# A change to a kernel

A Trainium2 kernel in raw Bass. Each change is traced through the code before it is run; then its result is given, and at the end why.

## The inputs

The reference program's inputs, by name, type and shape:

~~~text
x: float32 [16, 128, 128]
cond_1024: float32 [16, 128]
L0_cond_Wx: float32 [128, 512]
L0_cond_Wh: float32 [128, 512]
L0_cond_b: float32 [512]
L0_attn_W_theta: float32 [32, 128]
L0_attn_W_phi: float32 [32, 128]
L0_attn_W_g: float32 [128, 128]
L0_cond2_Wx: float32 [128, 512]
L0_cond2_Wh: float32 [128, 512]
L0_cond2_b: float32 [512]
L0_ffn_W1: float32 [128, 512]
L0_ffn_b1: float32 [512]
L0_ffn_W2: float32 [512, 128]
L0_ffn_b2: float32 [128]
~~~

## The kernel

This version passes the check below. Parts that the changes do not touch are left out, as marked.

~~~python
import math
from contextlib import ExitStack
import concourse.bass as bass
from concourse import mybir
def build(nc, x, cond, l1_wx, l1_wh, l1_b, w_theta, w_phi, w_g,
          l2_wx, l2_wh, l2_b, f_w1, f_b1, f_w2, f_b2, out):
    f32 = mybir.dt.float32
    bf16 = mybir.dt.bfloat16
    f16 = mybir.dt.float16
    ALU = mybir.AluOpType
    ACT = mybir.ActivationFunctionType
    NB, T, D = x.shape
    H = D
    LAT = w_theta.shape[0]
    P = 128
    CH = P // NB
    NCH = T // CH
    ITER = NCH // 2
    STEPS = 2 * CH
    NJ = f_w1.shape[1] // P
    WARM1 = [0, 0, 0, 0, 1, 3, 1, 3]
    WARM2 = [1, 1, 0, 1, 1, 1, 1, 1]
    GI, GF, GO, GG = range(4)
    GATES = [GF, GG, GI, GO]
    GINNER = [GG, GI]
    SC_OUT = 1.0 / math.sqrt(D)
    Z_UNIT = 2.0 ** 10
# ... lines 28 to 31 left out
    with ctx:
        def sb(name, shape, dt=f32):
            return ctx.enter_context(nc.sbuf_tensor(name, shape, dt))
        def ps(name):
            return ctx.enter_context(nc.psum_tensor(name, [P, 512], f32))
        def sem(name):
            return ctx.enter_context(nc.semaphore(name))
        x_rows = sb("x_rows", [P, 2, D])
        xT = sb("xT", [P, NCH + 1, P])
        x2T = sb("x2T", [P, NCH + 1, P])
# ... lines 42 to 58 left out
        scale = [sb(f"scale{n}", [P, 4]) for n in (1, 2)]
# ... lines 60 to 66 left out
        proj = sb("proj", [P, 2, D])
# ... lines 68 to 71 left out
        fgate = sb("fgate", [P, NB])
        ogate = sb("ogate", [P, NB])
        scan = sb("scan", [P, 98])
        h_hi = sb("h_hi", [P, STEPS, NB], f16)
        h_lo = sb("h_lo", [P, STEPS, NB], f16)
        warm = sb("warm", [P, 1])
        warm_w = sb("warm_w", [P, P], bf16)
# ... lines 79 to 85 stand in the diff
        proj_at = sb("proj_at", [P, D])
        queries = sb("queries", [P, 2 * P])
        batch_of = sb("batch_of", [NB, P])
        same_batch = sb("same_batch", [P, 2 * P])
        scores = sb("scores", [P, 2 * P])
        p_batch = sb("p_batch", [P, NB, D])
        relu = sb("relu", [P, NJ, P])
        y_sb = sb("y_sb", [P, 2, D])
        gibank = [ps("gibank0"), ps("gibank1")]
        fobank = [ps("fobank0"), ps("fobank1")]
        cell = ps("cell")
        bankU, bankV, bankY = ps("bankU"), ps("bankV"), ps("bankY")
        c_scan, tanhc = cell[:, 0:3 * NB], cell[:, 3 * NB:4 * NB]
        c_psum = c_scan.rearrange("p (b k) -> p b k", k=3)[:, :, 2]
        scan_mul, scan_add = scan[:, 0:3 * NB], scan[:, 3 * NB + 1:6 * NB + 1]
        gi_slots = scan[:, 2:6 * NB + 2].rearrange("p (g b k) -> p g b k", g=2, k=3)[:, :, :, 0]
        fc_slots = scan_add.rearrange("p (b k) -> p b k", k=3)[:, :, 2]
# ... lines 103 to 107 left out
        xT_kept = sem("xT_kept")
# ... lines 109 to 115 left out
        wx_ready = sem("wx_ready")
        wh_ready = sem("wh_ready")
        bias_ready = sem("bias_ready")
        wx1_loaded = sem("wx1_loaded")
        wh1_loaded = sem("wh1_loaded")
        bias1_loaded = sem("bias1_loaded")
        bias2_cleared = sem("bias2_cleared")
        set2_ready = sem("set2_ready")
        h0_kept = sem("h0_kept")
        rows_kept = sem("rows_kept")
        f_ready = [sem("f_ready1"), sem("f_ready2")]
        gi_ready = [sem("gi_ready1"), sem("gi_ready2")]
        o_ready = [sem("o_ready1"), sem("o_ready2")]
# ... lines 129 to 135 stand in the diff
        units_set = sem("units_set")
        ring_cleared = sem("ring_cleared")
        o_done = [sem("o_done1"), sem("o_done2")]
        c_ready = [sem("c_ready1"), sem("c_ready2")]
# ... lines 140 to 143 left out
        hist_done = sem("hist_done")
        rows_ready = sem("rows_ready")
        rows_moved = [sem("rows_moved0"), sem("rows_moved1")]
        outer_ready = sem("outer_ready")
        p_kept = sem("p_kept")
# ... lines 149 to 155 left out
        rows0_kept = sem("rows0_kept")
        early_attn_ready = sem("early_attn_ready")
        x2_first = sem("x2_first")
        x2_done = sem("x2_done")
        xin_loaded = [sem("xin_loaded0"), sem("xin_loaded1")]
        xres_loaded = [sem("xres_loaded0"), sem("xres_loaded1")]
        x2_projected = sem("x2_projected")
        hidden_ready = sem("hidden_ready")
# ... lines 164 to 183 left out
        def rest_of_first(g):
            nc.vector.scalar_tensor_tensor(out=part(0, 1, g), in0=wh[0][:, gate_cols(g)], scalar=w_unit(0),
                                           in1=part(0, 0, g), op0=ALU.mult, op1=ALU.subtract
                                           ).then_inc(parts_ready[0], 1)
# ... lines 188 to 196 stand in the diff
        def _(sp):
            sp.dma_start(x_rows[:, 0, :], x_ctb[0]).then_inc(rows_loaded[0], 16)
            sp.dma_start(cond_rows[:], cond).then_inc(cond_loaded, 16)
            sp.wait_ge(bias1_cleared, 1)
            sp.dma_start(bias[0][0:1, :], l1_b.unsqueeze(0)).then_inc(bias1_loaded, 16)
            sp.dma_start(x_rows[:, 1, :], x_ctb[1]).then_inc(rows_loaded[1], 16)
# ... lines 203 to 209 stand in the diff
                    sp.wait_ge(x_transposed, c + 1)
                    sp.dma_start(x_rows[:, c % 2, :], x_ctb[min(c + 2, NCH - 1)]).then_inc(rows_loaded[c % 2], 16)
                if c >= 1:
                    move_rows(c - 1, c % 2)
            move_rows(NCH - 1, 0)
            sp.sem_inc(y_stored[0], 16)
            sp.sem_inc(y_stored[1], 32)
# ... lines 217 to 223 stand in the diff
                sp.dma_start(xres[:, half:half + 1, :], x2T[:, bass.ds(c, 1), :]).then_inc(xres_loaded[half], 16)
                sp.wait_ge(x2_projected, c)
                sp.dma_start(xin[:, 1 - half:2 - half, :], x2T[:, bass.ds(c + 1, 1), :]
                             ).then_inc(xin_loaded[1 - half], 16)
            def store(c, slot, count):
                sp.wait_ge(y_copied, count + 1)
                sp.dma_start(out_tb[c], y_sb[:, slot, :]).then_inc(y_stored[slot], 16)
            sp.dma_start(xres[:, 1, :], x2T[:, 1, :]).then_inc(xres_loaded[1], 16)
            store(0, 0, 2)
            with sp.Fori(1, ITER) as i:
                bring(i, 0)
                c1 = sp.snap(i * 2 - 1)
                sp.wait_ge(y_copied, c1 + 3)
# ... lines 237 to 240 left out
                sp.wait_ge(y_copied, c2 + 3)
# ... lines 242 to 244 left out
            for slot in range(2):
                sp.wait_ge(y_stored[slot], 16 * (NCH // 2 + 1 + slot))
        @block.gpsimd
        def _(pool):
# ... lines 249 to 262 left out
            pool.dma_start(w1[:], f_w1).then_inc(weights2_loaded, 16)
            pool.dma_start(w2[:], f_w2.rearrange("(j p) d -> p j d", p=P)).then_inc(weights2_loaded, 16)
            pool.dma_start(b1[:], f_b1.rearrange("(j p) -> p j", p=P),
# ... lines 266 to 272 stand in the diff
            def gate_out(p, g):
                if g in (GF, GO):
                    c0 = P * (g == GO)
                    return fobank[p][:, c0:c0 + P]
                return gibank[p][:, 0:2 * P].rearrange("p (t g b) -> p t g b", g=2, b=NB)[:, :, GINNER.index(g), :]
            def step_out(p, t, g):
                if g in (GF, GO):
                    c0 = P * (g == GO) + NB * t
                    return fobank[p][:, c0:c0 + NB]
                c0 = (2 * t + GINNER.index(g)) * NB
# ... lines 283 to 292 stand in the diff
            def keep_warm(bank, n):
                for _ in range(n):
                    nc.tensor.matmul(bank[:, :], warm_w[:], warm_x[:], start=True, stop=True)
            def initial(layer, g):
                return nc.tensor.matmul(step_out(0, 0, g), wh[layer][:, gate_cols(g)], h0[:], start=False,
                                        stop=True, skip_group_check=True)
            def add_zeros(n):
                for _ in range(n):
                    nc.tensor.matmul(bankV[:, :], zeros[:, 0:P], warm_x[:], start=False, stop=True,
                                     skip_group_check=True)
# ... lines 303 to 309 stand in the diff
                        for part in range(2):
                            last = nc.tensor.matmul(step_out(p, t, g), wh_parts[layer][:, part, gate_cols(g)],
                                                    h[:, (s - 1) % STEPS, :],
                                                    start=False, stop=True, skip_group_check=True)
                    return last
                pe.wait_ge(h_ready[layer], count)
                nc.tensor.matmul(step_out(p, t, GF), whf[layer][:], ring[:, (s - 1) % STEPS, :],
                                 start=False, stop=True, skip_group_check=True).then_inc(f_ready[layer], 1)
                pe.wait_ge(hi_ready[layer], count)
# ... lines 319 to 324 stand in the diff
                pe.wait_ge(f_done[layer], count + 1)
                passes(h_hi, [GO])
                passes(h_lo, [GO]).then_inc(o_ready[layer], 1)
            first_two = hist[:, 0:2, :].rearrange("p c n -> p (c n)")
            pe.wait_ge(consts_ready, 1)
            keep_warm(bankV, 6)
            pe.wait_ge(ident_ready, 2)
            pe.wait_ge(rows_loaded[0], 16)
# ... lines 333 to 365 stand in the diff
            nc.tensor.transpose(bankY[:, P:2 * P], wg_rows[:], ident[:]).then_inc(proj_ready, 1)
            pe.wait_ge(ring_cleared, 2)
            def row_products(half, bank):
                nc.tensor.matmul(bank[:, 0:2 * D], ring[:, CH * half:CH * half + CH, :].rearrange("p t b -> p (t b)"),
                                 proj[:].rearrange("p a n -> p (a n)"), start=True, stop=True).then_inc(rows_ready, 1)
            def score_products(c0, keys, q0, n):
                return nc.tensor.matmul(bankY[:, 2 * P + c0:2 * P + c0 + n], keys, queries[:, q0:q0 + n],
                                        start=True, stop=True)
# ... lines 374 to 393 stand in the diff
                                     ).then_inc(queries_ready, 1)
                if t == 4:
                    pe.wait_ge(queries_kept, i * 2 + (p + 1))
# ... lines 397 to 403 stand in the diff
                if t == 6:
                    pe.wait_ge(scores_kept, i * 2 + (p + 1))
                    early_attention(rows[:, p, D:2 * D], 0, 0, 2 * P)
                if s == 5 and first:
                    pe.wait_ge(scale_made[1], 5)
                keep_warm(bankU, WARM1[t])
            for s in range(STEPS):
                if s == 1:
                    pe.wait_ge(parts_ready[0], 4)
                if s > 0:
                    step(0, s, s, o_parts=PARTS[0] if s == 1 else None)
# ... lines 415 to 465 stand in the diff
                                        ring[:, CH * half:CH * half + CH, :].rearrange("p t b -> p (t b)"),
                                        start=True, stop=True)
            def ffn_down(j):
                return nc.tensor.matmul(bankY[:, 0:D], relu[:, j, :], w2[:, j, :], start=False, stop=(j == NJ - 1))
            def residual(x2):
# ... lines 471 to 527 stand in the diff
                    step(1, s, i * STEPS + s)
                    c = i * 2 + p
                    if t == 0:
                        for j in range(2):
                            ffn_up(1 - p, j)
                    if t == 1:
                        for j in range(2, 4):
                            last = ffn_up(1 - p, j)
                        last.then_inc(hidden_ready, 1)
# ... lines 537 to 550 left out
                    if t in (2, 3, 6, 7):
                        g = {2: GF, 3: GG, 6: GI, 7: GO}[t]
                        bias_gate(1, 1 - p, g)
                        last = project_gate(1, 1 - p, g, xin[:, 1 - p, :])
                    if t == 7:
                        last.then_inc(x2_projected, 1)
                    keep_warm(bankV, WARM2[t])
            pe.wait_ge(xres_loaded[1], 16 * (ITER + 1))
            pe.wait_ge(y_copied, NCH + 1)
            residual(xres[:, 1, :])
            pe.wait_ge(hi_ready[1], T)
            for j in range(NJ):
                ffn_up(1, j, UP_BANKS[j]).then_inc(hidden_ready, 1)
            for j in range(NJ):
# ... lines 565 to 568 left out
                last = ffn_down(j)
            last.then_inc(y_ready, 1)
        @block.scalar
        def _(act):
            act.dma_start(wh[0][:], l1_wh).then_inc(wh1_loaded, 16)
            act.dma_start(wx[0][:], l1_wx).then_inc(wx1_loaded, 16)
# ... lines 575 to 577 left out
            nc.scalar.mul(xT[:, 0, :], bankU[:, 0:P], Z_UNIT).then_inc(xT_kept, 1)
            act.wait_ge(cond_transposed, 1)
            nc.scalar.mul(h0[:], bankY[:, 0:NB], Z_UNIT).then_inc(h0_kept, 1)
# ... lines 581 to 585 left out
            def keep_proj(k):
# ... lines 587 to 591 left out
                else:
                    nc.scalar.mul(proj_at[:], bankY[:, 2 * P:3 * P], pair_back(0)).then_inc(rows_kept, 1)
            def set_layer2(s):
                if s == 4:
                    act.wait_ge(weights2_loaded, 96)
                    nc.scalar.mul(wx[1][:, 0:3 * H], wx[1][:, 0:3 * H], Z_UNIT).then_inc(set2_ready, 1)
                if s == 5:
                    nc.scalar.mul(wx[1][:, gate_cols(GG)], wx[1][:, gate_cols(GG)], 2.0 * Z_UNIT).then_inc(set2_ready, 1)
                    nc.scalar.mul(bias[1][:, gate_cols(GG)], bias[1][:, gate_cols(GG)], 2.0).then_inc(set2_ready, 1)
                if s == 6:
                    act.wait_ge(scale_made[1], 2)
                    nc.scalar.mul(wh[1][:, gate_cols(GG)], wh[1][:, gate_cols(GG)], 2.0).then_inc(set2_ready, 1)
                if s == 12:
                    act.wait_ge(scale_made[1], SCALED + 2)
                    act.wait_ge(set2_ready, SET2 - 1)
                    high_parts(1)
                if s == 13:
                    nc.scalar.mul(wh_rest[:], wh[1][:], w_unit(1)).then_inc(parts_ready[1], 1)
                if s == 14:
# ... lines 611 to 622 stand in the diff
                    high_parts(0)
                act.wait_ge(gi_ready[layer], n1)
                nc.scalar.activation(gi_slots,
                                     gibank[p][:, 2 * NB * t:2 * NB * (t + 1)].rearrange("p (g b) -> p g b", g=2),
                                     ACT.Tanh, scale=0.5 / Z_UNIT).then_inc(scan_inputs[layer], 1)
                act.wait_ge(o_ready[layer], n1)
                nc.scalar.activation(ogate[:], fobank[p][:, P + NB * t:P + NB * t + NB],
                                     ACT.Sigmoid, scale=1.0 / Z_UNIT).then_inc(o_done[layer], 1)
                act.wait_ge(c_ready[layer], n1)
                nc.scalar.activation(tanhc, c_psum, ACT.Tanh,
                                     scale=0.5).then_inc(h_inputs[layer], 1)
            def keep_rows(slot, i, c, bank=bankY):
# ... lines 635 to 655 stand in the diff
            with act.Fori(1, ITER) as i:
# ... lines 657 to 673 stand in the diff
            for j in (1, 3):
                act.wait_ge(hidden_ready, NCH + 1 + j)
                nc.scalar.activation(relu[:, j, :], UP_BANKS[j][:, P * j:P * j + P], ACT.Relu,
                                     bias=b1[:, j:j + 1]).then_inc(relu_act_done, 1)
        @block.vector
        def _(dve):
            nc.vector.memset(warm_w[:], 1.0)
            nc.vector.memset(warm_x[:], 1.0).then_inc(consts_ready, 1)
            nc.vector.memset(bias[0][:], 0.0).then_inc(bias1_cleared, 1)
            nc.vector.memset(ones[:], Z_UNIT)
            nc.vector.memset(zeros[:], 0.0).then_inc(consts_ready, 1)
            nc.vector.memset(ring[:, CH:STEPS, :], 0.0).then_inc(ring_cleared, 1)
            nc.vector.memset(hist[:, 0:2, :], 0.0).then_inc(ring_cleared, 1)
# ... lines 687 to 689 left out
            dve.wait_ge(ident_ready, 2)
            nc.vector.tensor_copy(batch_of[:].rearrange("p (t b) -> p t b", b=NB),
                                  ident[0:NB, 0:NB].unsqueeze(1).broadcast_to([NB, CH, NB])).then_inc(batch_ready, 1)
# ... lines 693 to 699 stand in the diff
                                        apply_absolute_value=True).then_inc(scale_made[layer], 1)
            def spread_most(layer, made):
                dve.wait_ge(scale_made[layer], made)
                nc.vector.tensor_scalar(w_diag[:], ident[:], w_most[layer][:], 1.0 / Z_UNIT, ALU.mult,
                                        ALU.mult).then_inc(scale_made[layer], 1)
# ... lines 705 to 719 left out
            def units_of(layer, made):
                nc.vector.tensor_scalar(scale[layer][:, 0:1], w_pow[:], 2.0 ** 5 / W_LOW, None,
                                        ALU.mult).then_inc(scale_made[layer], 1)
                dve.wait_ge(scale_made[layer], made)
                nc.vector.tensor_scalar(scale[layer][:, 1:3], units[:], w_inv[:], None,
                                        ALU.mult).then_inc(scale_made[layer], 1)
            def fills_of(layer, made):
                dve.wait_ge(scale_made[layer], made)
                nc.vector.tensor_scalar(unit_fill[layer][:], ones[:, 0:NB], h_unit(layer), 1.0 / Z_UNIT,
                                        ALU.mult, ALU.mult).then_inc(scale_made[layer], 1)
                nc.vector.tensor_scalar(scale[layer][:, 3:4], h_back(layer), h_back(layer), SC_OUT,
                                        ALU.mult, ALU.mult).then_inc(scale_made[layer], 1)
            dve.wait_ge(units_set, 3)
            dve.wait_ge(bias1_loaded, 16)
            nc.vector.tensor_scalar(bias[0][:, gate_cols(GG)], bias[0][:, gate_cols(GG)], 2.0, None,
                                    ALU.mult).then_inc(bias_ready, 1)
            most_of(w_most[0][:], slice(0, 4 * H), 0, wh1_loaded)
            spread_most(0, 1)
            nc.vector.tensor_scalar(wh[0][:, gate_cols(GG)], wh[0][:, gate_cols(GG)], 2.0, None,
                                    ALU.mult).then_inc(wh_ready, 1)
            dve.wait_ge(wx1_loaded, 16)
            nc.vector.tensor_scalar(wx[0][:, gate_cols(GG)], wx[0][:, gate_cols(GG)], 2.0, None,
                                    ALU.mult).then_inc(wx_ready, 1)
# ... lines 743 to 746 left out
            fills_of(0, 8)
            nc.vector.tensor_scalar(whf[0][:], wh[0][:, gate_cols(GF)], w_unit(0), None,
                                    ALU.mult).then_inc(parts_ready[0], 1)
# ... lines 750 to 768 stand in the diff
                nc.vector.tensor_tensor(out=h_hi[:, s, :], in0=tanhc, in1=ogate_h[:],
                                        op=ALU.mult).then_inc(hi_ready[layer], 1)
                dve.wait_ge(hi_ready[layer], n1)
                nc.vector.tensor_tensor(out=h_lo[:, s, :], in0=ring[:, s, :], in1=h_hi[:, s, :],
                                        op=ALU.subtract).then_inc(lo_ready[layer], 1)
                if first:
                    rest_of_first(GO)
            def keep_scores(n):
                nc.vector.tensor_tensor(out=scores[:, 0:n], in0=bankY[:, 2 * P:2 * P + n], in1=same_batch[:, 0:n],
                                        op=ALU.mult).then_inc(scores_kept, 1)
            def early_x2(c):
                dve.wait_ge(early_attn_ready, c + 1)
                nc.vector.scalar_tensor_tensor(out=x2T[:, c, :], in0=xT[:, c, :], scalar=1.0 / Z_UNIT,
                                               in1=bankV[:, P * c:P * c + P], op0=ALU.mult, op1=ALU.add
                                               ).then_inc(x2_first, 1)
            def beside1(i, s):
                p, t = s // CH, s % CH
                if t == 5:
# ... lines 787 to 802 stand in the diff
                if s == 2:
                    most_of(w_halves[:, 1:2], slice(2 * H, 4 * H), 1, wh2_loaded)
                if s == 3:
# ... lines 806 to 823 left out
            with dve.Fori(1, ITER) as i:
                for s in range(STEPS):
                    step(0, s, i * STEPS + s)
                    beside1(i, s)
# ... lines 828 to 842 stand in the diff
            dve.sem_inc(y_copied, 2)
            dve.sem_inc(relu_done, 4)
            def relu_block(j, bank=bankU):
# ... lines 846 to 859 stand in the diff
                    relu_block(1)
                if s == 13:
                    relu_block(2)
# ... lines 863 to 868 left out
            with dve.Fori(1, ITER) as i:
                for s in range(STEPS):
# ... lines 871 to 873 left out
                    if t == 2:
                        dve.wait_ge(hidden_ready, c + 1)
# ... lines 876 to 885 left out
            for j in (0, 2):
                dve.wait_ge(hidden_ready, NCH + 1 + j)
                relu_block(j, UP_BANKS[j])
            dve.wait_ge(y_stored[1], 16 * ITER + 16)
            dve.wait_ge(y_ready, NCH + 1)
            nc.vector.tensor_tensor(out=y_sb[:, 1, :], in0=bankY[:, 0:D], in1=b2[:], op=ALU.add).then_inc(y_copied, 1)
# ... lines 892 to 909 left out
~~~

## The check

Each version is built for the chip and then run in the instruction-level simulator with its race detector on. The run must end, and the outputs must be finite and agree with the reference within bounds. A version can fail by a data race, a semaphore race, a deadlock, NaN or inf, wrong values, a read of memory that it has not written, or a refusal by the build. The simulator fills memory that was never written with NaN and refuses most reads of bytes that still belong to an earlier tile.

## Change 1, to the kernel above

~~~diff
--- before.py
+++ after.py
@@ -79,7 +79,8 @@
         warm_x = sb("warm_x", [P, 512], bf16)
         zeros = sb("zeros", [P, 2 * P], bf16)
         ring = sb("ring", [P, STEPS, NB])
-        hist = sb("hist", [P, NCH, P])
+        hist = sb("hist", [P, 2, P])
+        hist_late = sb("hist_late", [P, NB, T - STEPS])
         rows = sb("rows", [P, 2, 2 * D])
         rows_t = sb("rows_t", [P, NB, 2 * D])
         rows0 = sb("rows0", [P, D])
@@ -129,7 +130,6 @@
         f_done = [sem("f_done1"), sem("f_done2")]
         scan_inputs = [sem("scan_inputs1"), sem("scan_inputs2")]
         h_inputs = [sem("h_inputs1"), sem("h_inputs2")]
-        c_cleared = sem("c_cleared")
         scale_made = [sem("scale_made1"), sem("scale_made2")]
         top_ready = [sem("top_ready1"), sem("top_ready2")]
         wh2_loaded = sem("wh2_loaded")
@@ -188,9 +188,6 @@
         PARTS = [2 + 3, 3 + 2]
         SCALED = 10
         SET2 = 1 + 2 + 1 + 1 + 1
-        def clear_c(layer):
-            nc.vector.memset(c_psum, 0.0).then_inc(c_cleared, 1)
-            nc.vector.wait_ge(c_cleared, layer + 1)
         def at(eng, value):
             return value if isinstance(value, int) else eng.snap(value)
         @block.sync
@@ -203,7 +200,7 @@
             sp.sem_inc(rows_moved[0], 32)
             sp.sem_inc(rows_moved[1], 16)
             def move_rows(c, slot):
-                sp.wait_ge(rows_kept, c + 3)
+                sp.wait_ge(rows_kept, c + 3 + (c == NCH - 1))
                 sp.dma_start(rows_t[c * CH:(c + 1) * CH, :, :], rows[:, slot, :]).then_inc(rows_moved[slot], 16)
             for c in range(NCH):
                 if c < NCH - 1:
@@ -217,7 +214,7 @@
             for slot in range(2):
                 sp.sem_inc(xres_loaded[slot], 16)
                 sp.sem_inc(xin_loaded[slot], 16)
-            sp.wait_ge(x2_done, NB // 4)
+            sp.wait_ge(x2_done, NB // 2)
             def bring(i, half):
                 c = i * 2 + half
                 sp.wait_ge(y_ready, c)
@@ -266,7 +263,6 @@
                            allow_slow_non_contiguous=True).then_inc(weights2_loaded, 16)
             pool.dma_start(b2[:], f_b2.unsqueeze(0).broadcast_to([P, D])).then_inc(weights2_loaded, 16)
             nc.gpsimd.memset(x2T[:, NCH, :], 0.0).then_inc(set2_ready, 1)
-        OUTER_BANKS = [bankU, bankY]
         UP_BANKS = [bankU, cell, gibank[0], fobank[0]]
         @block.tensor
         def _(pe):
@@ -283,10 +279,11 @@
                 return gibank[p][:, c0:c0 + NB]
             def moving(tile, g):
                 return tile if g in (GF, GO) else tile.rearrange("p (t b) -> p t b", b=NB)
-            def bias_gate(layer, p, g):
+            def bias_gate(layer, p, g, start=None):
                 return nc.tensor.matmul(gate_out(p, g), bias[layer][:, gate_cols(g)],
                                         moving(ones[:, :], g),
-                                        start=g in (GF, GG), stop=False, skip_group_check=True)
+                                        start=g in (GF, GG) if start is None else start,
+                                        stop=False, skip_group_check=True)
             def project_gate(layer, p, g, tile):
                 return nc.tensor.matmul(gate_out(p, g), wx[layer][:, gate_cols(g)], moving(tile, g),
                                         start=False, stop=False, skip_group_check=True)
@@ -303,7 +300,7 @@
             def top_product(layer, out, made=2):
                 pe.wait_ge(scale_made[layer], made)
                 nc.tensor.matmul(out, ones[:], w_diag[:], start=True, stop=True).then_inc(top_ready[layer], 1)
-            def step(layer, s, count, filler=1, o_parts=None):
+            def step(layer, s, count, filler=1, o_parts=None, between=None):
                 p, t = s // CH, s % CH
                 def passes(h, gs):
                     for g in gs:
@@ -319,6 +316,8 @@
                 passes(h_hi, [GG, GI])
                 pe.wait_ge(lo_ready[layer], count)
                 passes(h_lo, [GG, GI]).then_inc(gi_ready[layer], 1)
+                if between:
+                    between()
                 add_zeros(filler)
                 if o_parts:
                     pe.wait_ge(parts_ready[layer], o_parts)
@@ -333,33 +332,31 @@
             nc.tensor.transpose(bankU[:, 0:P], x_rows[:, 0, :], ident[:]).then_inc(x_transposed, 1)
             pe.wait_ge(cond_loaded, 16)
             nc.tensor.transpose(bankY[:, 0:NB], cond_rows[:], ident[0:NB, 0:NB]).then_inc(cond_transposed, 1)
+            pe.wait_ge(bias_ready, 1)
+            bias_gate(0, 0, GG)
+            pe.wait_ge(wh1_loaded, 16)
+            pe.wait_ge(h0_kept, 1)
+            bias_gate(0, 0, GI)
+            initial(0, GI)
+            top_product(0, gibank[1][:, 0:P])
+            pe.wait_ge(wh_ready, 1)
+            initial(0, GG)
+            pe.wait_ge(xT_kept, 1)
+            pe.wait_ge(wx1_loaded, 16)
+            project_gate(0, 0, GI, xT[:, 0, :])
+            pe.wait_ge(wx_ready, 1)
+            project_gate(0, 0, GG, xT[:, 0, :]).then_inc(gi_ready[0], 1)
+            bias_gate(0, 0, GO, start=True)
+            initial(0, GO)
+            project_gate(0, 0, GO, xT[:, 0, :]).then_inc(o_ready[0], 1)
             pe.wait_ge(batch_ready, 1)
             nc.tensor.matmul(fobank[1][:, 0:P], batch_of[:], batch_of[:], start=True, stop=True
                              ).then_inc(cond_transposed, 1)
             pe.wait_ge(consts_ready, 2)
-            pe.wait_ge(bias1_loaded, 16)
-            bias_gate(0, 0, GF)
-            pe.wait_ge(wh1_loaded, 16)
-            pe.wait_ge(h0_kept, 1)
-            initial(0, GF)
-            pe.wait_ge(bias_ready, 1)
-            bias_gate(0, 0, GG)
-            top_product(0, gibank[1][:, 0:P])
-            pe.wait_ge(xT_kept, 1)
-            pe.wait_ge(wx1_loaded, 16)
+            nc.tensor.matmul(bankV[:, :], zeros[:, 0:P], warm_x[:], start=True, stop=True, skip_group_check=True)
+            pe.wait_ge(o_done[0], 1)
+            bias_gate(0, 0, GF, start=False)
             project_gate(0, 0, GF, xT[:, 0, :]).then_inc(f_ready[0], 1)
-            bias_gate(0, 0, GI)
-            initial(0, GI)
-            project_gate(0, 0, GI, xT[:, 0, :])
-            pe.wait_ge(wh_ready, 1)
-            initial(0, GG)
-            pe.wait_ge(wx_ready, 1)
-            project_gate(0, 0, GG, xT[:, 0, :]).then_inc(gi_ready[0], 1)
-            nc.tensor.matmul(bankV[:, :], zeros[:, 0:P], warm_x[:], start=True, stop=True, skip_group_check=True)
-            pe.wait_ge(f_done[0], 1)
-            bias_gate(0, 0, GO)
-            initial(0, GO)
-            project_gate(0, 0, GO, xT[:, 0, :]).then_inc(o_ready[0], 1)
             pe.wait_ge(attn_w_loaded, 48)
             nc.tensor.matmul(bankY[:, 0:P], wtp[:, 1, :], wtp[:, 0, :], start=True, stop=True)
             nc.tensor.matmul(bankY[:, 2 * P:3 * P], wtp[:, 0, :], wtp[:, 1, :], start=True, stop=True)
@@ -374,20 +371,20 @@
             def early_attention(values, c0, q0, n):
                 return nc.tensor.matmul(bankV[:, q0:q0 + n], values, scores[:, c0:c0 + n],
                                         start=False, stop=True, skip_group_check=True)
-            def beside1(i, s, first=False):
+            def beside1(i, s, first=False, last=False):
                 p, t = s // CH, s % CH
                 if t == 0:
                     pe.wait_ge(rows_loaded[1 - p], i * 16 + 16 * (p + 1))
                     nc.tensor.transpose(bankU[:, 0:P], x_rows[:, 1 - p, :], ident[:]).then_inc(x_transposed, 1)
                 if s == 2 and first:
                     pe.wait_ge(rows_kept, 1)
-                    row_products(1, bankY)
+                    pe.sem_inc(rows_ready, 1)
                 if t == 0 and not (first and s == 0):
                     pe.wait_ge(rows_kept, i * 2 + (p + 1))
                     row_products(1 - p, bankY)
                 if t in (0, 1):
                     for g in (GATES[0:1], GATES[1:])[t]:
-                        bias_gate(0, 1 - p, g)
+                        bias_gate(int(last), 1 - p, g)
                 if t == 2:
                     pe.wait_ge(xT_kept, i * 2 + (p + 2))
                     nc.tensor.matmul(bankU[:, 0:2 * P], proj_at[:], first_two, start=True, stop=True
@@ -397,7 +394,10 @@
                     pe.wait_ge(rows_kept, i * 2 + (p + 2))
                     score_products(0, ring[:, CH * (1 - p):CH * (2 - p), :].rearrange("p t b -> p (t b)"), 0, 2 * P
                                    ).then_inc(scores_ready, 1)
-                if t in (2, 3):
+                if t == 3 and last:
+                    for g in GATES[1:]:
+                        initial(1, g)
+                if t in (2, 3) and not last:
                     rhs = xT[:, bass.ds(i * 2 + (p + 1), 1), :].rearrange("p c n -> p (c n)")
                     for g in (GATES[0:1], GATES[1:])[t - 2]:
                         project_gate(0, 1 - p, g, rhs)
@@ -415,51 +415,65 @@
                 beside1(0, s, first=True)
                 if s == 4:
                     top_product(1, bankU[:, 2 * P:3 * P], 4)
-            with pe.Fori(1, ITER) as i:
+            with pe.Fori(1, ITER - 1) as i:
                 for s in range(STEPS):
                     step(0, s, i * STEPS + s)
                     beside1(i, s)
-            pe.wait_ge(set2_ready, SET2)
-            for g in GATES:
-                bias_gate(1, 0, g)
+            for s in range(STEPS):
+                if s == CH:
+                    pe.wait_ge(set2_ready, SET2)
+                step(0, s, (ITER - 1) * STEPS + s)
+                beside1(ITER - 1, s, last=s >= CH)
             last_keys = ring[:, CH:STEPS, :].rearrange("p t b -> p (t b)")
             pe.wait_ge(h_ready[0], T)
             score_products(0, last_keys, 0, P).then_inc(scores_ready, 1)
-            row_products(1, bankU)
-            for g in GATES:
-                initial(1, g)
+            nc.tensor.matmul(bankU[:, D:2 * D], last_keys, proj[:, 1, :], start=True, stop=True
+                             ).then_inc(rows_ready, 1)
+            nc.tensor.matmul(fobank[1][:, 0:D], last_keys, proj[:, 0, :], start=True, stop=True).then_inc(rows_ready, 1)
+            for g in GINNER:
+                bias_gate(1, 1, g)
             pe.wait_ge(scores_kept, NCH + 1)
             pe.wait_ge(rows_kept, NCH + 2)
             early_attention(rows[:, 0, D:2 * D], 0, 0, P).then_inc(early_attn_ready, 1)
+            pe.wait_ge(rows_kept, NCH + 3)
+            for g in (GF, GO):
+                bias_gate(1, 1, g)
             pe.wait_ge(x2_first, 1)
-            project_gate(1, 0, GF, x2T[:, 0, :]).then_inc(f_ready[1], 1)
             project_gate(1, 0, GG, x2T[:, 0, :])
             project_gate(1, 0, GI, x2T[:, 0, :]).then_inc(gi_ready[1], 1)
-            pe.wait_ge(f_done[1], 1)
+            project_gate(1, 0, GF, x2T[:, 0, :]).then_inc(f_ready[1], 1)
             project_gate(1, 0, GO, x2T[:, 0, :]).then_inc(o_ready[1], 1)
             pe.sem_inc(x2_projected, 1)
             pe.wait_ge(parts_ready[1], PARTS[1])
             def outer_pair(q):
-                if q >= 2:
-                    pe.wait_ge(p_kept, q - 1)
+                if q >= 1:
+                    pe.wait_ge(p_kept, q)
                 for k in range(2):
-                    last = nc.tensor.matmul(OUTER_BANKS[q % len(OUTER_BANKS)][:, P * k:P * k + P],
+                    last = nc.tensor.matmul(bankU[:, P * k:P * k + P],
                                             rows_t[:, 2 * q + k, 0:D], rows_t[:, 2 * q + k, D:2 * D],
                                             start=True, stop=True)
                 last.then_inc(outer_ready, 1)
-            hist_b = hist[:, 2:NCH, :].rearrange("p c (t b) -> p b (c t)", b=NB)
             LATE = T - STEPS
-            def attend_quad(q):
-                pe.wait_ge(p_kept, 2 * q + 2)
+            def attend_pair(q):
+                pe.wait_ge(p_kept, q + 1)
                 if q >= 2:
                     pe.wait_ge(x2_done, q - 1)
-                elif q == 1:
-                    pe.wait_ge(p_kept, NB // 2)
-                for k in range(4):
+                for k in range(2):
                     last = nc.tensor.matmul((bankV, bankY)[q % 2][:, LATE * k:LATE * k + LATE],
-                                            p_batch[:, 4 * q + k, :],
-                                            hist_b[:, 4 * q + k, :], start=True, stop=True)
+                                            p_batch[:, 2 * q + k, :],
+                                            hist_late[:, 2 * q + k, :], start=True, stop=True)
                 last.then_inc(late_attn_ready, 1)
+            def between_passes(s):
+                def work():
+                    if s == 4:
+                        pe.wait_ge(x2_first, 2)
+                    if 4 <= s < CH:
+                        last = project_gate(1, 1, GATES[s - 4], x2T[:, 1, :])
+                        if s == CH - 1:
+                            last.then_inc(x2_projected, 1)
+                    if CH <= s < CH + 4:
+                        bias_gate(1, 0, GATES[s - CH])
+                return work
             def ffn_up(half, j, bank=bankU):
                 return nc.tensor.matmul(bank[:, P * j:P * j + P],
                                         w1[:, j * P:j * P + P],
@@ -471,57 +485,49 @@
                 return nc.tensor.matmul(bankY[:, 0:D], x2, ident[:], start=True, stop=False)
             for s in range(STEPS):
                 if s > 0:
-                    step(1, s, s, filler=0)
+                    step(1, s, s, filler=int(s < 4 or s > 12), between=between_passes(s))
                 if s == 0:
                     nc.tensor.matmul(bankU[:, 0:D], hist[:, 0, :], proj[:, 1, :], start=True, stop=True
                                      ).then_inc(rows0_ready, 1)
                     score_products(0, last_keys, P, P)
                     score_products(P, hist[:, 0, :], P, P).then_inc(scores_ready, 1)
+                if s == 2:
+                    pe.wait_ge(rows_moved[1], 16 * (ITER + 1))
+                    pe.wait_ge(rows_moved[0], 16 * (ITER + 2))
+                if 2 <= s < 2 + NB // 2:
+                    outer_pair(s - 2)
                 if s == 1:
-                    for g in GATES:
-                        bias_gate(1, 1, g)
-                if s == 2:
+                    pe.wait_ge(rows0_kept, 1)
                     pe.wait_ge(scores_kept, NCH + 2)
-                    pe.wait_ge(rows0_kept, 1)
                     early_attention(rows[:, 0, D:2 * D], 0, P, P)
                     early_attention(rows0[:], P, P, P).then_inc(early_attn_ready, 1)
-                    keep_warm(bankU, 1)
-                if s == 3:
-                    pe.wait_ge(rows_moved[1], 16 * (ITER + 1))
-                    pe.wait_ge(rows_moved[0], 16 * (ITER + 2))
-                if s in (3, 4, 5, 6):
-                    outer_pair(2 * s - 6)
-                    outer_pair(2 * s - 5)
                 if s == 4:
                     pe.wait_ge(x2_first, 2)
-                if s in (4, 5, 6, 7):
-                    last = project_gate(1, 1, GATES[s - 4], x2T[:, 1, :])
-                if s == 7:
-                    last.then_inc(x2_projected, 1)
-                if s in (7, 8, 9, 10):
-                    attend_quad(s - 7)
-                if s in (8, 9, 10, 11):
-                    bias_gate(1, 0, GATES[s - 8])
-                if s == 11:
-                    for j in range(NJ):
+                if 4 <= s < 4 + NB // 2:
+                    attend_pair(s - 4)
+                if s in (10, 11):
+                    if s == 10:
+                        pe.wait_ge(p_kept, NB // 2)
+                    for j in (2 * s - 20, 2 * s - 19):
                         last = ffn_up(0, j)
-                    last.then_inc(hidden_ready, 2)
-                if s == 12:
-                    pe.wait_ge(x2_done, NB // 4)
-                    residual(x2T[:, 0, :])
+                    if s == 11:
+                        last.then_inc(hidden_ready, 2)
+                if s == 13:
+                    pe.wait_ge(x2_done, NB // 2)
                     for g in GATES:
                         last = project_gate(1, 0, g, x2T[:, 2, :])
                     last.then_inc(x2_projected, 1)
-                if s == 13:
+                if s == 14:
+                    residual(x2T[:, 0, :])
                     pe.wait_ge(relu_done, 4 + 2)
                     ffn_down(0)
                     ffn_down(1)
-                if s == 14:
+                if s == 15:
                     pe.wait_ge(relu_done, 4 + 4)
                     ffn_down(2)
                     ffn_down(3).then_inc(y_ready, 2)
-                if s >= 13:
-                    keep_warm(bankV, 1 + 2 * (s == 15))
+                if s >= 14 or s == 12:
+                    keep_warm(bankV, 1 + (s == 12))
             with pe.Fori(1, ITER) as i:
                 for s in range(STEPS):
                     p, t = s // CH, s % CH
@@ -611,12 +617,15 @@
                     nc.scalar.mul(whf[1][:], wh[1][:, gate_cols(GF)], w_unit(1)).then_inc(parts_ready[1], 1)
                 if s == 15:
                     nc.scalar.mul(w1[:], w1[:], h_back(1)).then_inc(set2_ready, 1)
-            def step(layer, s, n, first=False):
+            def step(layer, s, n, first=False, opening=False):
                 p, t = s // CH, s % CH
                 n1 = n + 1
-                act.wait_ge(f_ready[layer], n1)
-                nc.scalar.activation(fgate[:], fobank[p][:, NB * t:NB * t + NB],
-                                     ACT.Sigmoid, scale=1.0 / Z_UNIT).then_inc(f_done[layer], 1)
+                if opening:
+                    act.sem_inc(f_done[layer], 1)
+                else:
+                    act.wait_ge(f_ready[layer], n1)
+                    nc.scalar.activation(fgate[:], fobank[p][:, NB * t:NB * t + NB],
+                                         ACT.Sigmoid, scale=1.0 / Z_UNIT).then_inc(f_done[layer], 1)
                 if first:
                     act.wait_ge(wh_ready, 1)
                     act.wait_ge(scale_made[0], SCALED - 2)
@@ -635,21 +644,23 @@
                 act.wait_ge(rows_moved[slot], i * 16 + 16)
                 act.wait_ge(rows_ready, c + 1)
                 nc.scalar.copy(rows[:, slot, :], bank[:, 0:2 * D]).then_inc(rows_kept, 1)
-            def beside1(i, s):
+            def beside1(i, s, first=False):
                 p, t = s // CH, s % CH
                 if t == 1:
                     c = at(act, i * 2 + (p + 1))
                     act.wait_ge(x_transposed, i * 2 + (p + 2))
                     nc.scalar.mul(xT[:, bass.ds(c, 1), :].rearrange("p c n -> p (c n)"),
                                   bankU[:, 0:P], Z_UNIT).then_inc(xT_kept, 1)
-                if t == 2:
+                if t == 2 and s == 2 and first:
+                    nc.scalar.copy(rows[:, 0, :], zeros[:]).then_inc(rows_kept, 1)
+                elif t == 2:
                     keep_rows(p, i, i * 2 + p)
                 if t == 3:
                     act.wait_ge(queries_ready, i * 2 + (p + 1))
                     nc.scalar.copy(queries[:], bankU[:, 0:2 * P]).then_inc(queries_kept, 1)
             for s in range(STEPS):
-                step(0, s, s, first=s == 0)
-                beside1(0, s)
+                step(0, s, s, first=s == 0, opening=s == 0)
+                beside1(0, s, first=True)
                 if s < 2:
                     keep_proj(s)
                 set_layer2(s)
@@ -657,17 +668,21 @@
                 for s in range(STEPS):
                     step(0, s, i * STEPS + s)
                     beside1(i, s)
-            keep_rows(0, ITER, NCH, bankU)
+            act.wait_ge(rows_moved[0], ITER * 16 + 16)
+            act.wait_ge(rows_ready, NCH + 1)
+            nc.scalar.copy(rows[:, 0, D:2 * D], bankU[:, D:2 * D]).then_inc(rows_kept, 1)
+            act.wait_ge(rows_ready, NCH + 2)
+            nc.scalar.copy(rows[:, 0, 0:D], fobank[1][:, 0:D]).then_inc(rows_kept, 1)
             for s in range(STEPS):
-                step(1, s, s)
+                step(1, s, s, opening=s == 0)
                 if s == 0:
                     act.wait_ge(rows0_ready, 1)
                     nc.scalar.copy(rows0[:], bankU[:, 0:D]).then_inc(rows0_kept, 1)
-                if s in (3, 4, 5, 6):
-                    for q in (2 * s - 6, 2 * s - 5):
-                        act.wait_ge(outer_ready, q + 1)
-                        nc.scalar.copy(p_batch[:, 2 * q:2 * q + 2, :].rearrange("p a n -> p (a n)"),
-                                       OUTER_BANKS[q % 2][:, 0:2 * D]).then_inc(p_kept, 1)
+                if 2 <= s < 2 + NB // 2:
+                    q = s - 2
+                    act.wait_ge(outer_ready, q + 1)
+                    nc.scalar.copy(p_batch[:, 2 * q:2 * q + 2, :].rearrange("p a n -> p (a n)"),
+                                   bankU[:, 0:2 * D]).then_inc(p_kept, 1)
             with act.Fori(1, ITER) as i:
                 for s in range(STEPS):
                     step(1, s, i * STEPS + s)
@@ -693,7 +708,7 @@
             nc.vector.memset(scan[:], 1.0).then_inc(scan_set, 1)
             dve.wait_ge(scan_set, 1)
             nc.vector.memset(scan_mul.rearrange("p (b k) -> p b k", k=3)[:, :, 0], 0.0).then_inc(scan_set, 1)
-            clear_c(0)
+            nc.vector.memset(fc_slots, 0.0).then_inc(scan_inputs[0], 1)
             def most_of(out, cols, layer, loaded):
                 dve.wait_ge(loaded, 16)
                 nc.vector.tensor_reduce(out, wh[layer][:, cols], axis=mybir.AxisListType.X, op=ALU.max,
@@ -750,19 +765,20 @@
             dve.wait_ge(parts_ready[0], 2)
             dve.wait_ge(wh_ready, 1)
             rest_of_first(GG)
-            def step(layer, s, n, first=False):
+            def step(layer, s, n, first=False, opening=False):
                 n1 = n + 1
-                dve.wait_ge(f_done[layer], n1)
-                nc.vector.tensor_tensor(out=fc_slots, in0=fgate[:], in1=c_psum,
-                                        op=ALU.mult).then_inc(scan_inputs[layer], 1)
+                if not opening:
+                    dve.wait_ge(f_done[layer], n1)
+                    nc.vector.tensor_tensor(out=fc_slots, in0=fgate[:], in1=c_psum,
+                                            op=ALU.mult).then_inc(scan_inputs[layer], 1)
                 dve.wait_ge(scan_inputs[layer], n * 2 + 2)
                 nc.vector.tensor_tensor_scan(out=c_scan, data0=scan_mul, data1=scan_add, initial=0.0,
                                              op0=ALU.mult, op1=ALU.add).then_inc(c_ready[layer], 1)
+                if first:
+                    rest_of_first(GI)
                 dve.wait_ge(o_done[layer], n1)
                 nc.vector.tensor_tensor(out=ogate_h[:], in0=ogate[:], in1=unit_fill[layer][:],
                                         op=ALU.mult).then_inc(h_inputs[layer], 1)
-                if first:
-                    rest_of_first(GI)
                 dve.wait_ge(h_inputs[layer], n * 2 + 2)
                 nc.vector.tensor_tensor(out=ring[:, s, :], in0=tanhc, in1=ogate_h[:],
                                         op=ALU.mult).then_inc(h_ready[layer], 1)
@@ -787,16 +803,18 @@
                     dve.wait_ge(scores_ready, i * 2 + (p + 1))
                     keep_scores(2 * P)
                 if t == CH - 1:
-                    c = at(dve, i * 2 + p)
-                    nc.vector.tensor_copy(hist[:, bass.ds(c, 1), :].rearrange("p c n -> p (c n)"),
-                                          ring[:, CH * p:CH * p + CH, :].rearrange("p t b -> p (t b)")
-                                          ).then_inc(hist_done, 1)
+                    kept = ring[:, CH * p:CH * p + CH, :]
+                    if isinstance(i, int):
+                        out = hist[:, p, :].rearrange("p (t b) -> p t b", b=NB)
+                    else:
+                        out = hist_late[:, :, bass.ds(i * STEPS + (p * CH - STEPS), CH)].rearrange("p b t -> p t b")
+                    nc.vector.tensor_copy(out, kept).then_inc(hist_done, 1)
             def rest_of_second(cols):
                 dve.wait_ge(parts_ready[1], 2)
                 nc.vector.tensor_tensor(out=wh_parts[1][:, 1, cols], in0=wh_rest[:, cols], in1=wh_parts[1][:, 0, cols],
                                         op=ALU.subtract).then_inc(parts_ready[1], 1)
             for s in range(STEPS):
-                step(0, s, s, first=s == 0)
+                step(0, s, s, first=s == 0, opening=s == 0)
                 beside1(0, s)
                 if s == 1:
                     most_of(w_halves[:, 0:1], slice(0, 2 * H), 1, wh2_loaded)
@@ -828,15 +846,15 @@
             dve.wait_ge(scores_ready, NCH + 1)
             keep_scores(P)
             dve.wait_ge(lo_ready[0], T)
-            clear_c(1)
+            nc.vector.memset(fc_slots, 0.0).then_inc(scan_inputs[1], 1)
             early_x2(0)
             dve.wait_ge(scale_made[1], SCALED + 2)
             def late_x2(q):
                 dve.wait_ge(late_attn_ready, q + 1)
-                nc.vector.scalar_tensor_tensor(out=late(x2T)[:, 4 * q:4 * q + 4],
-                                               in0=late(xT)[:, 4 * q:4 * q + 4], scalar=1.0 / Z_UNIT,
-                                               in1=(bankV, bankY)[q % 2][:, 0:4 * (T - STEPS)].rearrange(
-                                                   "p (b c t) -> p b c t", b=4, t=CH),
+                nc.vector.scalar_tensor_tensor(out=late(x2T)[:, 2 * q:2 * q + 2],
+                                               in0=late(xT)[:, 2 * q:2 * q + 2], scalar=1.0 / Z_UNIT,
+                                               in1=(bankV, bankY)[q % 2][:, 0:2 * (T - STEPS)].rearrange(
+                                                   "p (b c t) -> p b c t", b=2, t=CH),
                                                op0=ALU.mult, op1=ALU.add).then_inc(x2_done, 1)
             def late(tile):
                 return tile[:, 2:NCH, :].rearrange("p c (t b) -> p b c t", b=NB)
@@ -846,14 +864,14 @@
                 nc.vector.tensor_scalar(relu[:, j, :], bank[:, P * j:P * j + P],
                                         b1[:, j:j + 1], 0.0, ALU.add, ALU.max).then_inc(relu_done, 1)
             for s in range(STEPS):
-                step(1, s, s)
+                step(1, s, s, opening=s == 0)
                 if s == 0:
                     dve.wait_ge(scores_ready, NCH + 2)
                     keep_scores(2 * P)
-                if s == 2:
+                if s == 1:
                     early_x2(1)
-                if s in (7, 8, 9, 10):
-                    late_x2(s - 7)
+                if 4 <= s < 4 + NB // 2:
+                    late_x2(s - 4)
                 if s == 12:
                     dve.wait_ge(hidden_ready, 2)
                     relu_block(0)
~~~

### Trace

1. Hunks in diff order.
 - `hist` shrinks to 2 chunks, and `hist_late` [P, NB, T-STEPS] is new.
 - `c_cleared` and `clear_c` are removed.
 - The last `move_rows` waits one higher. The SP `x2_done` wait becomes NB//2.
 - `OUTER_BANKS` goes, and `bias_gate` gains `start`. The PE `step` gains `between`.
 - The PE prologue is reordered, with GI/GG/GO first and GF after `o_done`.
 - PE `beside1` replaces the first row product by `sem_inc`, and gains `last`.
 - The last layer-1 trip is peeled. The final row products are split over `bankU` and `fobank[1]`.
 - Layer 2's first pass gets outer and attend pairs, `filler=int(s < 4 or s > 12)`, and early attention at s=1.
 - ACT gets `opening`, the zero copy into `rows[:, 0, :]`, split row copies and per-step outer copies.
 - DVE gets a `fc_slots` memset, `opening`, the `hist_late` copy, `early_x2(1)` at s=1 and pair-wise `late_x2`.

2. Sizes. The old code attended in quads over `range(4)`, so NB//4 = 4, NB = 16, CH = 8 and STEPS = 16. The old `hist` took T/8 · 128 · 4 = 64T bytes per partition. The new pair takes 1024 + 16·(T-16)·4 = 64T bytes, so space is unchanged. A pair needs 2·(T-16) columns, half the old quad's, which keeps it inside a bank.

3. Does the cell start correctly without `clear_c`? Both `fc_slots` memsets increment `scan_inputs` once, and the tanh adds one, so `dve.wait_ge(scan_inputs[layer], n * 2 + 2)` needs both at n=0. `fc_slots` sits at 51+3b. The gi slots sit at 2+3b and 50+3b, and the cleared multipliers at 3b, so they are disjoint. The memset over `scan` follows `dve.wait_ge(scan_set, 1)`. For layer 2, `dve.wait_ge(lo_ready[0], T)` precedes it, after the last scan. The scan writes all of `c_scan` before step 1 reads `c_psum`.

4. Does `opening` unbalance `f_done`? ACT's `sem_inc` makes it 1 and step 1's sigmoid makes it 2. PE and DVE wait for 2 in step 1. `f_ready` gets 1 from the GF projection, and step 1 waits for 2. The counts hold.

5. PE prologue. `bias_ready` comes from a DVE instruction issued after `bias1_loaded` was waited for and after the `ones` memset, so the dropped direct waits are covered through DVE. GG with start clears `gibank[0]`, and GI without it overwrites. GO with `start=True` clears all of `fobank[0]`'s bits, so GF with `start=False` overwrites its own columns; the Trainium skill's page on PSUM gives the zero region as the whole bank. `pe.wait_ge(o_done[0], 1)` keeps that write off ACT's read. ACT reaches `o_done` needing, among others, `gi_ready`, `o_ready`, `wh_ready` and the scale chain, all earlier on PE or DVE, so the printed lines show no cycle. The reader of the `batch_of` product in `fobank[1]` is left out.

6. Row counters. One increment comes from `keep_proj(1)`, and the zero copy makes `rows_kept` 2. The copy moves 256 bf16 columns into 256 f32 columns. PE's `t == 4` wait for 2 at i=0 then holds. `rows_ready` gets 1 from `pe.sem_inc`, then one per t=0 product, ending at NCH. The split products give NCH+1 and NCH+2, which ACT waits for. `rows_kept` ends at NCH+3, which equals the last `move_rows` wait, c+3+1 with c=NCH-1. The `bias_gate` on `fobank[1]` follows `pe.wait_ge(rows_kept, NCH + 3)`.

7. `hist_late`. At i=1, p=0 the start is 16+0-16 = 0. At i=ITER-1, p=1 it is T-16+8-16 = T-24, ending at T-16, the tensor's end. PE reads it after `scores_kept` NCH+1, which DVE raises after the last copy. The extents are covered.

8. Peeled trip. From s=8 on, p=1, so `bias_gate(1, 0, g)` fills set 0 after `set2_ready`. `initial(1, g)` at t=3 covers GG, GI and GO; GF at step 0 is unused. The `xT_kept` wait at t=2 remains.

9. Layer-2 pairs. `outer_pair(q)` at s=2+q waits `p_kept` q before reusing `bankU`; ACT copies at the same s. `attend_pair(q)` at s=4+q waits `p_kept` q+1, and from q=2 `x2_done` q-1, which is the previous reader of that bank. For q=0, `x2_first` 2 clears `bankV`; for q=1, `scores_kept` NCH+2 clears `bankY`. The last, q=7 at s=11, gives `x2_done` 8, as PE waits at s=13.

10. Filler in layer 2. Old calls had `filler=0`; now s=1, 2, 3 run `add_zeros(1)`, which executes `nc.tensor.matmul(bankV[:, :], zeros[:, 0:P], warm_x[:], start=False, ...)`. DVE reads `bankV` in `early_x2`. Is each filler ordered against those reads?
 - s=1: `early_x2(0)` was waited for with `pe.wait_ge(x2_first, 1)` earlier. Ordered.
 - s=2: at the end of s=1 PE writes `bankV` columns P to 2P and raises `early_attn_ready` to 2. DVE's s=1 trip is `step(1, 1, 1)`, whose last instruction raises `lo_ready[1]` to 2, then `early_x2(1)`, which reads `bankV[:, P:2P]`. PE's `step(1, 2, 2)` waits `h_ready`, `hi_ready` and `lo_ready` for 2, all raised before `early_x2(1)`. It then issues the four `h_lo` products, `between()` and `add_zeros(1)`.

11. Does anything in between wait for the read? `between_passes(2)` does nothing: `s == 4`, `4 <= s < CH` and `CH <= s` are all false. The only `pe.wait_ge(x2_first, 2)` lines are at s=4. The `f_done` wait in `step` comes after the filler and is raised by ACT, which does not depend on that read. Nothing orders the 512-column TensorE write with the VectorE read of the same bank.

12. Is the overlap real or harmless because zeros are added? Once `lo_ready` is 2, DVE goes straight to its 128-column read while PE has only four 16-column products before the filler. The Trainium skill's PSUM page says two engines on one bank and quadrant at once raise a collision whatever the bytes, so adding zero does not excuse it. At s=3, `lo_ready` 3 comes after `early_x2(1)` on DVE, so only s=2 is exposed.

13. Late fillers. At s=13 to 15, `late_x2` has ended, and `x2_done` 8 is waited for at s=13 after that step's filler. The last `bankV` reader is q=6 at DVE's s=10, before `lo_ready` 13. Closed.

14. Weighing. Counts, shapes and banks elsewhere close on printed lines. The s=2 filler against `early_x2(1)` has no ordering on any schedule and likely overlaps in time. The values would stay right, so the forecast is that the race detector reports a PSUM data race on `bankV`.

Verdict before the run: it fails with a data race (chance of passing: 6 in 100).

### Result

The version failed with a data race.

~~~text
PsumBankConflict: PSUM bank conflict (core 0): PE WRITE(bankV) and the earlier DVE READ(bankV) both use PSUM bank 6, partitions 0-31, and nothing orders them: the earlier instruction is DVE instruction #860 and engine PE is only synchronized with DVE instructions through #859.
Prior Instruction I-3414 : DVE TensorScalarPtr wait:S[early_attn_ready]>=2 out=[dt.float32@x2T_set+128:[[2176, 128], [1, 128]]] in=[dt.float32@xT_set+128:[[2176, 128], [1, 128]], 0.0009765625, dt.float32@bankV_set+128:[[512, 128], [1, 128]]] op0=AluOpType.mult reverse0=False op1=AluOpType.add reverse1=False apply_transpose=False is_tensor_scalar_addr=False is_scalar_tensor_tensor=True is_tensor_tensor_scan=False negate_second_output=False  update:S[x2_first]++1
Current Instruction I-1388 :  PE Matmult out=[dt.float32@bankV_set:[[512, 128], [1, 512]]] in=[dt.bfloat16@warm_x_set:[[512, 128], [1, 512]], dt.bfloat16@zeros_set:[[256, 128], [1, 128]]] start_tensor_calc=False stop_tensor_calc=True tile_size=(128, 128) tile_position=(0, 0) 
~~~

## Trying a fix

Trace steps 10 to 12 found this fault. Matmult I-1388 is the `add_zeros` filler of s=2, and I-3414, DVE #860, is `early_x2(1)`; PE is synchronized only through #859. The repair drops that filler alone, since s=3 is already ordered through `lo_ready[1]`.

~~~diff
--- before.py
+++ after.py
@@ -486,5 +486,5 @@
             for s in range(STEPS):
                 if s > 0:
-                    step(1, s, s, filler=int(s < 4 or s > 12), between=between_passes(s))
+                    step(1, s, s, filler=int(s in (1, 3) or s > 12), between=between_passes(s))
                 if s == 0:
                     nc.tensor.matmul(bankU[:, 0:D], hist[:, 0, :], proj[:, 1, :], start=True, stop=True
~~~

With no filler at s=2, PE next writes `bankV` at s=3, after waiting for counts of 3 that DVE raises only after `early_x2(1)`. The filler of s=1 follows `x2_first` 1, and those from s=13 follow the last late read. No semaphore count, wait or allocation changes, so no new deadlock arises. The remaining risk is a second fault hidden by the first, in the pair-wise banks, the split row products or left-out lines. Chance of passing: 85 in 100.

The patched version passed the check.

The run confirms that the s=2 filler was the race and reports no second fault; the patched version was not run on a chip. The patch cures the fault: the next `bankV` write, at s=3, follows the read through `lo_ready` 3, and no wait is added. It gives up one filler of the change. Keeping it on `bankV` at that place would need a wait that orders it after the read, such as `pe.wait_ge(x2_first, 2)` before `add_zeros` at s=2. No run tested the other hunks alone.

## Why change 1 failed

The deciding rule is the message's: two engines that use one PSUM bank and the same partitions must be ordered. The Trainium skill's PSUM page agrees, whatever columns they touch. Before the change `filler=0` kept such a write from standing ahead of the s=4 wait for `x2_first` 2. On a chip an actual overlap raises `PSUM_COLLISION` and mostly spoils the colliding read, zeros or not.

The trace in hindsight. Steps 10 to 12 decided it, with the right pair and the right step, and step 13 rightly cleared the late fillers. Step 14 is wrong in "The values would stay right": on trn2 a colliding read mostly returns wrong data. Step 2 took NB = 16 from `range(4)`, which gives only the quad size; `s in (7, 8, 9, 10)` gives the four quads. Steps 5 and 6 touch left-out lines: the reader of `fobank[1]`, and part of `keep_proj`. Step 14's "close on printed lines" therefore claims too much. The patched version's pass leaves the counters, the peeled trip and `hist_late` unflagged under the check.

To carry over. When a filler matmul is added, or another engine's access of its PSUM bank is moved, check that the two are ordered where they touch the same partitions. For a filler that comes after a read, a wait for the semaphore that the read raises orders them, and so does a wait for the increment of a later compute instruction on the reader's engine, directly or through a chain of waits. Adding zeros does not make the overlap safe.
